# A change to a kernel

A Trainium2 kernel in raw Bass. Each change is traced through the code before it is run; then its result is given, and at the end why.

## The inputs

From the reference program:

~~~python
kernel_name = 'mk_macaron_d2_jaxref_r8_9b4be4'
~~~

The reference program's inputs, by name, type and shape:

~~~text
L0_attn_x: float32 [1, 2048, 128]
L0_attn_log_A: float32 [128, 64]
L0_attn_B_param: float32 [128, 64]
L0_attn_C_param: float32 [128, 64]
L0_attn_D_param: float32 [128]
L0_attn_log_dt: float32 [128]
L0_attn_ln_gamma: float32 [128]
L0_attn_ln_beta: float32 [128]
L0_attn_W_out: float32 [128, 128]
L0_attn_b_out: float32 [128]
L0_ffn_wqkv: float32 [2, 128, 1536]
L0_ffn_q_scale: float32 [2, 64]
L0_ffn_k_scale: float32 [2, 64]
L0_ffn_wo: float32 [2, 512, 128]
L0_ffn_ln_g: float32 [2, 128]
L0_ffn_ln_b: float32 [2, 128]
L0_ffn_w1: float32 [2, 128, 682]
L0_ffn_b1: float32 [2, 682]
L0_ffn_w2: float32 [2, 341, 128]
L0_ffn_b2: float32 [2, 128]
L1_attn_u_w: float32 [256, 128]
L1_attn_u_b: float32 [256]
L1_attn_v_w: float32 [256, 128]
L1_attn_v_b: float32 [256]
L1_attn_o_w: float32 [128, 256]
L1_attn_o_b: float32 [128]
L1_attn_t_zero: float32 [8, 1]
L1_attn_t_pos: float32 [8, 255]
L1_ffn_w_router: float32 [128, 8]
L1_ffn_w1: float32 [8, 128, 512]
L1_ffn_b1: float32 [8, 512]
L1_ffn_w2: float32 [8, 512, 128]
L1_ffn_b2: float32 [8, 128]
~~~

## The kernel

This version passes the check below. Parts that the changes do not touch are left out, as marked.

~~~python
from contextlib import ExitStack
import numpy as np
import concourse.bass as bass
from concourse import mybir
F32 = mybir.dt.float32
BF16 = mybir.dt.bfloat16
U32 = mybir.dt.uint32
I32 = mybir.dt.int32
ALU = mybir.AluOpType
ACT = mybir.ActivationFunctionType
AX = mybir.AxisListType
P = 128
T = 2048
DM = 128
C = 512
NCH = T // C
TILES = C // P
HEADS, DH, WIN = 8, 64, 64
HP = HEADS // 2
# ... lines 20 to 23 left out
L = 64
NL = T // L
NE, MH = 8, 512
MB = MH // P
VW = DH + 1
NT = 2 * T // P + NE - 1
ROW = DM + 1
REGION = T
SLOTS = NE * REGION + (NT + 1) * P
CLEARS = 12
# ... lines 34 to 38 left out
def shape_constants():
# ... lines 40 to 51 left out
    rot = np.stack([np.concatenate([a.T, a.T], 0) for a in qk], 1).astype(f)
# ... lines 53 to 72 left out
    cols = [ident, centre, mean, heads, flip, taps, decays, expert, back,
            np.full((P, 1), LN_EPS), np.full((P, 1), 2.0 ** (SS_SHIFT - 84)),
            np.full((P, 1), 0.5 * SS_SHIFT * LN2), np.zeros((P, 1)),
            earlier, np.ones((P, P)), counts, slots, token, i[:, None], spare]
    return rot, mask.astype(f), np.concatenate(cols, 1).astype(f)
NPRM_A, NPRM_M = 4, 9
WA_COLS = 3 * INNER + HP * DM + NPRM_A
WM_COLS = 2 * HID + 3 * DM + NPRM_M
# ... lines 81 to 87 stand in the diff
        top = [0]
        def cols(n):
            a = arena[:, top[0]:top[0] + n]
            top[0] += n
            return a
        def sem(name):
            return ctx.enter_context(nc.semaphore(name))
        X = cols(T)
        YA, YB = cols(T + 4), cols(T + 4)
        H2 = cols(T)
        ROT = cols(4 * T).rearrange("p (k t) -> p k t", k=4)
        WA, WM = [cols(WA_COLS) for _ in range(2)], [cols(WM_COLS) for _ in range(2)]
        CST = cols(7 * P + 2 * L + NE + 5 + 3 * T // P + NT + 2)
        MASK = cols(T // 2).bitcast(BF16)
        IDENTB = cols(P // 2).bitcast(BF16)
        R = cols(2 * NE * MH)
        SSMP = cols(SSM_COLS + 2 * DM)
# ... lines 105 to 125 left out
        parts = []
        for n in (NS, NS, NS, 1, 1, 1, 1, 1, DM, DM, DM, DM, DM, DM, DM):
            parts.append(SSMP[:, o:o + n])
            o += n
        (log_a, prm_b, prm_c, log_dt, prm_d, ln_gamma, ln_beta, b_out,
         log_a_t, prm_b_t, prm_c_t, log_dt_row, w_out, edt_row, a64_row) = parts
# ... lines 132 to 138 stand in the diff
        HM = cols(3 * C).rearrange("p (k n) -> p k n", k=3)
        YM = cols(T + 4)
        mx, rec = [cols(2 * TILES).rearrange("p (b n) -> p b n", b=2) for _ in range(2)]
# ... lines 142 to 145 left out
        RS = rs
        RAW = H2[:, 0:2 * C].rearrange("p (k n) -> p k n", k=2)
        SWAP = H2[:, 2 * C:4 * C].rearrange("p (k n) -> p k n", k=2)
        ROTV = ROT.rearrange("p (k s) t -> p k s t", k=2)
        o = 0
        KP = R[:, o:o + HP * (WIN + C)].rearrange("p (h n) -> p h n", h=HP)
# ... lines 152 to 200 left out
        ZEROS = YM[:, 4:4 + SLOTS * ROW // P // CLEARS]
        bank01 = ctx.enter_context(nc.psum_tensor("bank01", [P, 2 * C], F32))
        bank = [bank01[:, 0:C], bank01[:, C:2 * C]]
        bank += [ctx.enter_context(nc.psum_tensor(f"bank{i}", [P, C], F32)) for i in range(2, 8)]
        kernel_dram = nc.dram_tensor("ssm_kernel", [P, 2 * L - 1], F32, kind="Internal")
# ... lines 206 to 215 stand in the diff
            "mask_done", "pool_init", "x_ffn", "x_ssm", "x_unit")]
        e_exp, e_prod, e_done, u_mm, u_evac, state_mm, state_evac, state_scan = [sem(n) for n in (
            "e_exp", "e_prod", "e_done", "u_mm", "u_evac", "state_mm", "state_evac", "state_scan")]
        y_mm, y_evac, yt_mm, yt_evac, wout_mm, ssm_sum = [sem(n) for n in (
            "y_mm", "y_evac", "yt_mm", "yt_evac", "wout_mm", "ssm_sum")]
        router_mm, route_dve, router_exp, rank_mm, rank_dve, xtok_mm, xtok_done, rows_zero, rows_cleared, rows_out = [sem(n) for n in (
            "router_mm", "route_dve", "router_exp", "rank_mm", "rank_dve", "xtok_mm", "xtok_done", "rows_zero", "rows_cleared", "rows_out")]
        map_dve, xt_mm, xt_done, w1_done, dst_done, y_done, diag_done = [sem(n) for n in (
            "map_dve", "xt_mm", "xt_done", "w1_done", "dst_done", "y_done", "diag_done")]
        rows_in, outs_out, outs_in = [[sem(f"{n}_{b}") for b in range(4)] for n in ("rows_in", "outs_out", "outs_in")]
        rms_sq, rms_mm, rms_sqrt, rms_dve, xn_done, uv_mm, uv_silu, gated, uo_mm, unit_sum = [sem(n) for n in (
            "rms_sq", "rms_mm", "rms_sqrt", "rms_dve", "xn_done", "uv_mm", "uv_silu", "gated", "uo_mm", "unit_sum")]
        ln_cen, ln_sq, ln_var, ln_log, ln_rstd, ln_mid, ln_out = [sem("ln_" + n) for n in (
            "cen", "sq", "var", "log", "rstd", "mid", "out")]
        mlp_out, yb_ready = sem("mlp_out"), sem("yb_ready")
        copied, swap_in, rs_out, rs_in = sem("copied"), sem("swap_in"), sem("rs_out"), sem("rs_in")
        proj, cos_done, sin_done, rot_sum, halo, sq_done, ss_mm, ss_log, ss_rstd, unit_done = [sem(n) for n in (
            "proj", "cos_done", "sin_done", "rot_sum", "halo", "sq_done", "ss_mm", "ss_log", "ss_rstd", "unit_done")]
        v_mm, v_evac, s_mm, s_max, s_sub, pt_mm, pt_evac, o_mm, o_rec, o_norm = [sem(n) for n in (
            "v_mm", "v_evac", "s_mm", "s_max", "s_sub", "pt_mm", "pt_evac", "o_mm", "o_rec", "o_norm")]
        ot_mm, ot_evac, wo_mm = sem("ot_mm"), sem("ot_evac"), sem("wo_mm")
        mn_cen, mn_sq, mn_var, mn_log, mn_rstd, mn_mid, mn_out = [sem("mn_" + n) for n in (
            "cen", "sq", "var", "log", "rstd", "mid", "out")]
        g_mm, a_mm, gl_done, hm_done, w2_mm = [sem(n) for n in (
            "g_mm", "a_mm", "gl_done", "hm_done", "w2_mm")]
        h_mm, h_gelu, o2_mm, acc_mm, x_moe = [sem(n) for n in ("h_mm", "h_gelu", "o2_mm", "acc_mm", "x_moe")]
        def need(eng, s, n):
            eng.wait_ge(s, n + CREDIT)
        def give_credit(eng, mine):
            for s in mine:
                eng.sem_inc(s, CREDIT)
        plan, norms, seen = [], 0, {"F": 0, "S": 0, "M": 0, "U": 0}
        for kind in stages:
            plan.append((kind, norms, seen[kind]))
            norms += {"F": 1, "S": 2, "M": 1, "U": 1}[kind] * NCH
            seen[kind] += 1
        def uses(b, run, t):
# ... lines 253 to 259 stand in the diff
                eng.wait_ge(x_ffn, NCH * (run + 1))
            elif kind == "S":
                eng.wait_ge(x_ssm, NCH)
            elif kind == "M":
                eng.wait_ge(x_moe, NCH * (run + 1))
            else:
                eng.wait_ge(x_unit, NCH)
        def after(eng, s, n):
            if n > 0:
                eng.wait_ge(s, n)
        def bank2_read(eng, run, s):
# ... lines 271 to 316 stand in the diff
            for k, (kind, norm0, run) in enumerate(plan):
                if kind == "F":
                    for step in range(STEPS):
                        n = STEPS * run + step
                        sp.wait_ge(copied, 2 * n + 2)
                        after(sp, sin_done, n)
                        for part in range(4):
                            to, frm = part * 32, (part ^ 1) * 32
                            sp.dma_start(SWAP[to:to + 32], RAW[frm:frm + 32]).then_inc(swap_in, 16)
# ... lines 326 to 335 left out
                if kind == "S":
                    x_whole(sp, k)
                    sp.dma_start(E[0:L], ins["log_a_row"].partition_broadcast(L)).then_inc(e_in, 16)
                    sp.wait_ge(kt_done, 1)
                    sp.dma_start(kernel_dram.ap(), KC).then_inc(kernel_out, 16)
                    sp.wait_ge(kernel_out, 16)
                    sp.dma_start(TG[0:L], bass.AP(kernel_dram.ap().tensor, 0, [[1, L], [2 * L - 1, DM], [1, L]])).then_inc(toeplitz_in, 16)
                if kind == "M":
                    x_whole(sp, k)
                    sp.dma_start(WR, ins["mwr"]).then_inc(moe_s_in, 16)
                    sp.dma_start(MB1, ins["mb1"]).then_inc(moe_s_in, 16)
                    sp.dma_start(MB2, ins["mb2"].partition_broadcast(P)).then_inc(moe_s_in, 16)
# ... lines 348 to 351 left out
                    for t in range(NT):
# ... lines 353 to 357 left out
                        sp.dma_start(XG[:, t % 4], rows_dram.ap()[bass.ds(row, P), :]).then_inc(rows_in[t % 4], 16)
# ... lines 359 to 364 left out
                if kind == "U":
                    x_whole(sp, k)
                    sp.dma_start(WU, ins["unit"]).then_inc(unit_in, 16)
            x_whole(sp, len(plan))
            sp.dma_start(out, X).then_inc(x_out, 16)
            sp.wait_ge(x_out, 16)
        @block.tensor
        def _(pe):
# ... lines 373 to 379 left out
            def norm(src, n0, ready):
                for c in range(NCH):
                    ready(c)
                    centred(src, c)
                    if c:
                        variance(n0, c - 1)
                variance(n0, NCH - 1)
            def ffn(norm0, run):
                def project(s, n):
                    hp, c, d = s % HP, s // HP % NCH, s // (HP * NCH)
                    if d == 0:
# ... lines 391 to 396 stand in the diff
                        w0 = k * INNER + hp * P
                        mm(bank[k], w_qkv[d][:, w0:w0 + P], src, start=True, stop=True).then_inc(proj, 1)
                def transpose_out(s, n, at):
                    pe.wait_ge(o_norm, 2 * n + 2)
                    bank7_read(pe, run, at)
                    for t in range(TILES):
                        last = nc.tensor.transpose(bank[7][:, t * P:(t + 1) * P], ON[:, n % 2, t], ident)
# ... lines 404 to 409 stand in the diff
                def scores(s, n):
                    hp = s % HP
                    pe.wait_ge(unit_done, n + 1)
                    for w in range(2 * TILES):
                        r0, c0 = WIN * (w % 2), P * (w // 2)
                        for to, frm, width in ([(0, WIN, WIN), (WIN, 0, WIN)] if w % 2 == 0 else [(0, 0, P)]):
                            for e in range(2):
                                p0 = e * DH
                                last = mm(bank[3 + e][r0:r0 + WIN, c0 + to:c0 + to + width],
                                          QF[p0:p0 + DH, w * WIN:(w + 1) * WIN],
                                          KP[p0:p0 + DH, hp, w * WIN + frm:w * WIN + frm + width],
                                          start=False, stop=True, skip_group_check=True)
                    last.then_inc(s_mm, 1)
                def values(s, n):
                    hp, g = s % HP, 2 * NCH * run + s // HP
                    after(pe, o_norm, 2 * n)
                    if hp == 0:
                        pe.wait_ge(v_carry, 2 * g + 2)
                        pe.wait_ge(v_shift, g + 1)
                    for e in range(2):
                        pe.wait_ge(pt_evac, 2 * n + e + 1)
                        for w in range(2 * TILES):
                            t, r0 = w // 2, WIN * (w % 2)
                            last = mm(bank[5 + e][r0:r0 + WIN, t * VW:(t + 1) * VW], PRT[:, e, w * WIN:(w + 1) * WIN],
                                      (VS if w % 2 == 0 else V)[:, t, 2 * hp + e, :], start=True, stop=True)
                        last.then_inc(o_mm, 1)
# ... lines 436 to 442 left out
                def project_v(g, s):
                    d, c, gg = g // NCH, g % NCH, 2 * NCH * run + g
                    for t in range(TILES):
# ... lines 446 to 453 stand in the diff
                            pe.wait_ge(v_evac, TILES * gg + t - 1)
# ... lines 455 to 457 left out
                def transpose_scores(s, n):
                    for e in range(2):
                        pe.wait_ge(s_sub, 2 * n + e + 1)
                        for t in range(TILES):
                            last = nc.tensor.transpose(bank[3 + e][:, t * P:(t + 1) * P], PR[:, e, t * P:(t + 1) * P], ident)
                        last.then_inc(pt_mm, 1)
                def output(g, s):
                    d, gg = g // NCH, 2 * NCH * run + g
                    pe.wait_ge(ot_evac, HP * (gg + 1))
                    for hp in range(HP):
                        last = mm(bank[7][:], w_o[d][:, hp], OT[:, hp], start=(hp == 0), stop=(hp == HP - 1))
                    last.then_inc(wo_mm, 1)
# ... lines 470 to 477 stand in the diff
                    else:
                        bank2_read(pe, run, s)
                    pe.wait_ge(mn_sq, gg + 1)
                    mm(bank[2][:], mean, MSQ, start=True, stop=True).then_inc(mn_var, 1)
# ... lines 482 to 487 stand in the diff
                        elif s < STEPS:
                            pe.wait_ge(ss_log, STEPS * run + s + 1)
                        else:
                            bank2_read(pe, run, s)
# ... lines 492 to 499 stand in the diff
                def mlp_output(g, s):
                    d, gg = g // NCH, 2 * NCH * run + g
                    pe.wait_ge(hm_done, 3 * gg + 3)
                    if s < STEPS:
                        pe.wait_ge(ss_log, STEPS * run + s + 1)
                    else:
                        bank2_read(pe, run, s)
# ... lines 507 to 540 stand in the diff
                    if q >= 4:
# ... lines 542 to 556 left out
                pe.wait_ge(toeplitz_in, 16)
# ... lines 558 to 575 left out
            def mixture(norm0, moe):
# ... lines 577 to 597 left out
                pe.wait_ge(moe_s_in, 48 * (moe + 1))
# ... lines 599 to 609 left out
                pe.wait_ge(moe_w_in, 32)
# ... lines 611 to 656 left out
            def unit(norm0):
                pe.wait_ge(unit_in, 16)
# ... lines 659 to 663 left out
                for c in range(NCH + 1):
# ... lines 665 to 670 left out
                    if c:
# ... lines 672 to 676 left out
                                      start=(k == 0), stop=(k == 1))
# ... lines 678 to 688 stand in the diff
                    ssm(norm0)
                elif kind == "M":
                    mixture(norm0, run)
                elif kind == "U":
                    unit(norm0)
        @block.scalar
        def _(act):
# ... lines 696 to 712 left out
            def norm(n0):
                for c in range(NCH):
                    norm_square(n0, c)
                    if c:
                        norm_root(n0, c - 1)
                norm_root(n0, NCH - 1)
            def ffn(run):
                def evacuate_scores(n):
                    for e in range(2):
                        act.wait_ge(pt_mm, 2 * n + e + 1)
                        after(act, o_mm, 2 * (n - 1) + e + 1)
                        A(PRT[:, e], bank[3 + e][:], ACT.Exp, bias=zero_c).then_inc(pt_evac, 1)
                def copy_out(s, n):
# ... lines 726 to 731 stand in the diff
                    after(act, ss_mm, n)
                    act.wait_ge(proj, 2 * n + 2)
                    A(SQ, bank01[:], ACT.Square).then_inc(sq_done, 1)
                def evacuate_out(s, n):
                    act.wait_ge(ot_mm, n + 1)
                    after(act, wo_mm, n // HP)
                    A(OT[:, s % HP], bank[7][:], ACT.Copy).then_inc(ot_evac, 1)
                def inverse_norm(n):
# ... lines 740 to 742 left out
                    after(act, rs_out, 16 * n)
                    A(SRSTD, SLOG, ACT.Exp, scale=-0.5, bias=unshift_c).then_inc(ss_rstd, 1)
# ... lines 745 to 750 stand in the diff
                    after(act, o_mm, 2 * HP * gg)
                    A(VS[WIN:P, 0], V[WIN:P, TILES - 1], ACT.Copy).then_inc(v_carry, 1)
                    act.wait_ge(v_carry, 2 * gg + 1)
# ... lines 754 to 758 left out
                    A(VS[WIN:P, 1:TILES], V[WIN:P, 0:TILES - 1], ACT.Copy).then_inc(v_carry, 1)
                def mlp_norm(gg):
                    act.wait_ge(mn_cen, gg + 1)
                    A(MSQ, bank[7][:], ACT.Square).then_inc(mn_sq, 1)
                    act.wait_ge(mn_var, gg + 1)
                    A(MLT, bank[2][:], ACT.Ln, bias=eps_c).then_inc(mn_log, 1)
# ... lines 765 to 789 stand in the diff
                A(edt, log_dt, ACT.Exp, bias=zero_c).then_inc(table_act, 1)
                A(a_t[L:P], log_a_t[L:P], ACT.Exp, bias=zero_c[L:P]).then_inc(table_act, 1)
                A(edt_row, log_dt_row, ACT.Exp, bias=zero_c).then_inc(table_act, 1)
# ... lines 793 to 801 left out
            def ssm(norm0):
                A(a64_row[L:P], a_t[L:P], ACT.Exp, scale=float(L), bias=zero_c[L:P]).then_inc(table_act, 1)
                act.wait_ge(e_in, 16)
# ... lines 805 to 869 left out
            def unit(norm0):
                act.wait_ge(unit_in, 16)
# ... lines 872 to 879 left out
                for c in range(NCH):
                    if c >= 2:
                        act.wait_ge(uo_mm, c - 1)
# ... lines 883 to 888 stand in the diff
                if kind == "S" and k:
# ... lines 890 to 898 stand in the diff
                elif kind == "S":
                    norm(norm0 + NCH)
                    ssm(norm0)
                elif kind == "M":
# ... lines 903 to 908 left out
        def _(dve):
            TT = nc.vector.tensor_tensor
            STT = nc.vector.scalar_tensor_tensor
# ... lines 912 to 917 left out
            def small_tables():
                dve.wait_ge(ssm_in, 16)
                TT(cb, prm_c, prm_b, ALU.mult).then_inc(table_dve, 1)
                TT(cb_t[L:P], prm_c_t[L:P], prm_b_t[L:P], ALU.mult).then_inc(table_dve, 1)
                dve.wait_ge(table_dve, 2)
                dve.wait_ge(table_act, 4)
                nc.vector.tensor_scalar(a_c, a_c, edt, -1.0, ALU.mult, ALU.mult).then_inc(table_dve, 1)
                nc.vector.tensor_scalar(cb, cb, edt, None, ALU.mult).then_inc(table_dve, 1)
                STT(out=a_t[L:P], in0=a_t[L:P], scalar=-1.0, in1=edt_row[L:P], op0=ALU.mult, op1=ALU.mult).then_inc(table_dve, 1)
                TT(cb_t[L:P], cb_t[L:P], edt_row[L:P], ALU.mult).then_inc(table_dve, 1)
            def tables():
                nc.vector.memset(KC[:, L:2 * L - 1], 0.0)
                taps_at = lambda b: slice(KTN * b, KTN * b + KTN)
                for b in range(L // KTN + 1):
# ... lines 932 to 935 left out
                    if b:
# ... lines 937 to 940 left out
                        nc.vector.tensor_reduce(KC[:, taps_at(b - 1)], v, AX.X, ALU.add).then_inc(kt_sum, 1)
                dve.wait_ge(kt_sum, L // KTN)
                TT(KC[:, L - 1:L], KC[:, L - 1:L], prm_d, ALU.add).then_inc(kt_done, 1)
# ... lines 944 to 953 left out
            def affine(gain, bias):
                def write(c, n):
# ... lines 956 to 960 left out
                    nc.vector.tensor_scalar(H2[:, c * C:(c + 1) * C], buf, gain, bias, ALU.mult, ALU.add).then_inc(ln_out, 1)
                return write
            def ffn(run):
                by_row = lambda a: a.rearrange("p (t k) -> p t k", t=TILES)
                def normalise(s, n):
                    hp = s % HP
                    dve.wait_ge(rs_in, 32 * (n + 1))
# ... lines 968 to 975 stand in the diff
                    for e in range(2):
                        nc.vector.tensor_reduce(mx[:, e], by_row(bank[3 + e][:]), AX.X, ALU.max).then_inc(s_max, 1)
# ... lines 978 to 983 stand in the diff
                    after(dve, pt_mm, 2 * n)
                    for e in range(2):
                        dve.wait_ge(s_max, 2 * n + e + 1)
                        TT(by_row(PR[:, e]), by_row(bank[3 + e][:]), wide(mx[:, e], P), ALU.subtract).then_inc(s_sub, 1)
                def divide(n):
                    o = [bank[5 + e][:, 0:TILES * VW].rearrange("p (t n) -> p t n", n=VW) for e in range(2)]
                    after(dve, ot_mm, n - 1)
                    for e in range(2):
                        dve.wait_ge(o_mm, 2 * n + e + 1)
                        nc.vector.reciprocal(rec[:, e].unsqueeze(2), o[e][:, :, DH:VW]).then_inc(o_rec, 1)
                    for e in range(2):
                        dve.wait_ge(o_rec, 2 * n + e + 1)
                        TT(ON[:, n % 2, :, e * DH:(e + 1) * DH], o[e][:, :, 0:DH], wide(rec[:, e], DH), ALU.mult).then_inc(o_norm, 1)
# ... lines 997 to 1002 stand in the diff
                    STT(out=HM[0:m, j], in0=bank[7][0:m, :], scalar=prm[0:m, 2 + j:3 + j], in1=GL[0:m, j],
                        op0=ALU.add, op1=ALU.mult).then_inc(hm_done, 1)
                def shift_v(gg):
                    dve.wait_ge(v_evac, TILES * (gg + 1))
                    nc.vector.tensor_scalar(VS[0:WIN], V[0:WIN], 1.0, None, ALU.mult).then_inc(v_shift, 1)
# ... lines 1008 to 1015 left out
                def mlp_residual(g, gg):
# ... lines 1017 to 1019 left out
                    if run == 0 and g == 0 and "M" in stages:
                        dve.wait_ge(rows_cleared, CLEARS * 16)
                    for p0, p1, shift in halves:
                        frm = slice(c + shift, c + shift + C)
                        to = YM[p0:p1, frm] if g < NCH else XT2[p0:p1]
                        last = STT(out=to, in0=bank[2][p0:p1, :], scalar=prm[p0:p1, 8:9], in1=YB[p0:p1, frm],
                                   op0=ALU.add, op1=ALU.add)
                    last.then_inc(mlp_out, 1)
                    if g >= NCH:
                        dve.wait_ge(mlp_out, gg + 1)
                        STT(out=X[:, c:c + C], in0=XT2, scalar=0.5, in1=X[:, c:c + C], op0=ALU.mult, op1=ALU.add).then_inc(x_ffn, 1)
                def mlp_norm(g, gg):
                    prm = prm_m[g // NCH]
                    dve.wait_ge(mn_rstd, gg + 1)
                    TT(MSQ, bank[7][:], MLT, ALU.mult).then_inc(mn_mid, 1)
# ... lines 1035 to 1072 stand in the diff
                nc.vector.tensor_copy(A64[L:P], wide(a64_row[L:P], NL)).then_inc(ssm_sum, 1)
                dve.wait_ge(ssm_sum, 1)
# ... lines 1075 to 1081 left out
                for q in range(8):
# ... lines 1083 to 1085 left out
                    if q % 4 == 3:
# ... lines 1087 to 1089 left out
                        nc.vector.tensor_tensor_scan(flat(UH), flat(A64), flat(SS), 0.0, ALU.mult, ALU.add).then_inc(state_scan, 1)
                for q in range(NCH):
                    c = slice(q * C, (q + 1) * C)
                    dve.wait_ge(wout_mm, q + 1)
                    STT(out=SSO[:, c], in0=bank[q][:], scalar=b_out, in1=YB[:, c], op0=ALU.add, op1=ALU.add).then_inc(ssm_sum, 1)
                    dve.wait_ge(ssm_sum, 4 + q)
                    TT(X[:, c], X[:, c], SSO[:, c], ALU.add).then_inc(x_ssm, 1)
            def mixture(norm0, moe):
# ... lines 1098 to 1103 left out
                part = lambda c, m: bank[4 + c][:, m * w:(m + 1) * w].rearrange("p (t e) -> p t e", e=NE)
# ... lines 1105 to 1145 left out
                def update(c):
                    cc = slice(c * C, (c + 1) * C)
                    dve.wait_ge(acc_mm, NCH * moe + c + 1)
                    STT(out=X[:, cc], in0=bank[6 + c % 2][:], scalar=0.5, in1=X[:, cc], op0=ALU.mult, op1=ALU.add).then_inc(x_moe, 1)
# ... lines 1150 to 1186 left out
                dve.wait_ge(moe_w_in, 32)
# ... lines 1188 to 1196 left out
                def out_bias(t, g):
# ... lines 1198 to 1200 left out
                    TT(YO[:, t % 4], bank[4 + t % 2][:, 0:DM], MB2[:, bass.ds(expert[t] * DM, DM)], ALU.add).then_inc(y_done, 1)
                def destination(t, g):
# ... lines 1203 to 1205 left out
                    STT(out=DST[:, t % 4:t % 4 + 1], in0=XG[:, t % 4, DM:DM + 1], scalar=VALID[:, t:t + 1],
                        in1=SPARE[:, t:t + 1], op0=ALU.mult, op1=ALU.add).then_inc(dst_done, 1)
# ... lines 1208 to 1222 left out
            def unit():
                for c in range(NCH):
                    r = H2[:, c * C:(c + 1) * C]
                    dve.wait_ge(rms_sqrt, c + 1)
                    nc.vector.tensor_scalar(r, r, 1e-8, None, ALU.add).then_inc(rms_dve, 1)
# ... lines 1228 to 1231 left out
                for c in range(NCH + 1):
# ... lines 1233 to 1237 left out
                    if c:
                        cc, b = slice((c - 1) * C, c * C), (c - 1) % 2
                        dve.wait_ge(uo_mm, c)
                        STT(out=lt[:, b], in0=bank[4 + b][:], scalar=WU[:, 6 * P + 6:6 * P + 7], in1=YB[:, cc],
                            op0=ALU.add, op1=ALU.add).then_inc(unit_sum, 1)
                        dve.wait_ge(unit_sum, c)
                        TT(X[:, cc], X[:, cc], lt[:, b], ALU.add).then_inc(x_unit, 1)
            dve.wait_ge(cst_in, 16)
            affines = 0
            for k, (kind, norm0, run) in enumerate(plan):
                if kind == "F":
                    nc.vector.memset(YA[DH:P, 0:1], 0.0)
                if kind != "M":
                    norm_chunks(norm0, shifted if kind == "F" else plain)
                if k == 0:
# ... lines 1253 to 1260 stand in the diff
                    ffn(run)
                elif kind == "S":
# ... lines 1263 to 1265 left out
                    ssm(norm0)
# ... lines 1267 to 1271 left out
        def _(pool):
            def mixture(moe):
                pool.wait_ge(rows_cleared, CLEARS * 16)
                for c in range(NCH):
# ... lines 1276 to 1278 left out
                    for t in range(c * TILES, (c + 1) * TILES):
                        for j in range(2):
                            nc.gpsimd.indirect_dma_start(
                                out=rows_dram.ap(), out_offset=bass.IndirectOffsetOnAxis(ap=SLOT[:, t, j:j + 1], axis=0),
                                in_=XTOK[:, j, t], in_offset=None).then_inc(rows_out, 16)
                for t in range(NT):
                    g = moe * NT + t
                    pool.wait_ge(dst_done, g + 1)
                    pool.wait_ge(y_done, g + 1)
# ... lines 1288 to 1293 stand in the diff
            for k, (kind, norm0, run) in enumerate(plan):
                if kind == "M":
                    mixture(run)
                if kind == "S":
                    if "M" in stages:
                        pool.wait_ge(rows_cleared, CLEARS * 16)
# ... lines 1300 to 1311 left out
                if k:
                    x_whole(pool, k)
                nc.gpsimd.memset(KP, 0.0).then_inc(pool_init, 1)
# ... lines 1315 to 1333 stand in the diff
    a = {k: np.asarray(v) for k, v in inputs.items()}
    rot, mask, cst = shape_constants()
    col = lambda v: v.reshape(-1, 1)
    half = DH // 2
    wa, wm = [], []
# ... lines 1339 to 1355 left out
    ssm = np.concatenate([la, b_, c_, col(a["L0_attn_log_dt"]), col(a["L0_attn_D_param"]), col(a["L0_attn_ln_gamma"]),
# ... lines 1357 to 1374 left out
    ins = {k[3:]: nc.dram_tensor(k, v.shape, F32, kind="ExternalInput").ap() for k, v in arrays.items()}
# ... lines 1376 to 1379 left out
~~~

## The check

Each version is built for the chip and then run in the instruction-level simulator with its race detector on. The run must end, and the outputs must be finite and agree with the reference within bounds. A version can fail by a data race, a semaphore race, a deadlock, NaN or inf, wrong values, a read of memory that it has not written, or a refusal by the build. The simulator fills memory that was never written with NaN and refuses most reads of bytes that still belong to an earlier tile.

## Change 1, to the kernel above

~~~diff
--- before.py
+++ after.py
@@ -81,7 +81,7 @@
 SSM_COLS = 3 * NS + 5 + 3 * DM + DM + DM
 ROUTE_STEPS, RANK_STEPS, MAP_STEPS = 10, 8, 23
 STEPS = HP * 2 * NCH
-ROUNDS = STEPS + HP + 3
+ROUNDS = STEPS + 2 * HP
 def macaron_kernel(nc, ins, out, stages="FSFMUM"):
     with ExitStack() as ctx:
         arena = ctx.enter_context(nc.sbuf_tensor("arena", [P, 53200], F32))
@@ -132,7 +132,8 @@
         HC = cols(C)
         ta, tb = cols(C), cols(C)
         rs, sq, lt = [cols(2 * C).rearrange("p (b n) -> p b n", b=2) for _ in range(3)]
-        TA, TB, PR, PRT = [cols(2 * C).rearrange("p (k n) -> p k n", k=2) for _ in range(4)]
+        TA = cols(4 * C).rearrange("p (b k n) -> p b k n", b=2, k=2)
+        TB, PR, PRT = [cols(2 * C).rearrange("p (k n) -> p k n", k=2) for _ in range(3)]
         QF, HN, MSQ, MLT, XT2 = [cols(C) for _ in range(5)]
         ON = cols(2 * C).rearrange("p (b t n) -> p b t n", b=2, t=TILES)
         OT = cols(HP * C).rearrange("p (h n) -> p h n", h=HP)
@@ -206,10 +207,12 @@
         rstd_dram = nc.dram_tensor("rstd", [2, 8, C // 2], F32, kind="Internal")
         rows_dram = nc.dram_tensor("moe_rows", [SLOTS, ROW], F32, kind="Internal")
         outs_dram = nc.dram_tensor("moe_outs", [2 * T + NT * P, DM], F32, kind="Internal")
-        x_in, cst_in, rot_in, mask_in, ssm_in, kernel_out, toeplitz_in, e_in = [sem(n) for n in (
-            "x_in", "cst_in", "rot_in", "mask_in", "ssm_in", "kernel_out", "toeplitz_in", "e_in")]
-        wa_in, wm_in, v_carry, v_shift, moe_w_in, moe_s_in, unit_in, x_out = [sem(n) for n in (
-            "wa_in", "wm_in", "v_carry", "v_shift", "moe_w_in", "moe_s_in", "unit_in", "x_out")]
+        cst_in, mask_in, ssm_in, kernel_out, toeplitz_in, e_in = [sem(n) for n in (
+            "cst_in", "mask_in", "ssm_in", "kernel_out", "toeplitz_in", "e_in")]
+        x_in, rot_in = [[sem(f"{n}_{c}") for c in range(NCH)] for n in ("x_in", "rot_in")]
+        wa_in, wm_in = [[sem(f"{n}_{d}") for d in range(2)] for n in ("wa_in", "wm_in")]
+        v_carry, v_shift, moe_w_in, moe_s_in, unit_in, x_out = [sem(n) for n in (
+            "v_carry", "v_shift", "moe_w_in", "moe_s_in", "unit_in", "x_out")]
         table_dve, table_act, kt_prod, kt_weighed, kt_sum, kt_exp, kt_done, gt_prod, gt_exp, gt_done = [sem(n) for n in (
             "table_dve", "table_act", "kt_prod", "kt_weighed", "kt_sum", "kt_exp", "kt_done", "gt_prod", "gt_exp", "gt_done")]
         mask_done, pool_init, x_ffn, x_ssm, x_unit = [sem(n) for n in (
@@ -253,7 +256,8 @@
             return run * len(range(b, NT, 4)) + len(range(b, t, 4))
         def x_whole(eng, k):
             if k == 0:
-                eng.wait_ge(x_in, 16)
+                for c in range(NCH):
+                    eng.wait_ge(x_in[c], 16)
                 return
             kind, _, run = plan[k - 1]
             if kind == "F":
@@ -271,46 +275,37 @@
             for p in range(s - 1, -1, -1):
                 hp, g = p % HP, p // HP
                 if hp == 0 and 0 <= g - 2 < 2 * NCH:
+                    return eng.wait_ge(mn_log, 2 * NCH * run + g - 1)
+                if hp == 1 and 0 <= g - 2 < 2 * NCH:
                     return eng.wait_ge(gl_done, 3 * (2 * NCH * run + g - 1))
-                if hp == 1 and g < 2 * NCH:
+                if hp == 2 and g < 2 * NCH:
                     return eng.wait_ge(v_evac, TILES * (2 * NCH * run + g + 1))
-                if hp == 2 and 0 <= g - 2 < 2 * NCH:
+                if hp == 3 and 0 <= g - 2 < 2 * NCH:
                     return eng.wait_ge(mlp_out, 2 * NCH * run + g - 1)
-                if hp == 3 and 0 <= g - 1 < 2 * NCH:
-                    return eng.wait_ge(mn_log, 2 * NCH * run + g)
                 if p < STEPS:
                     return eng.wait_ge(ss_log, STEPS * run + p + 1)
         def bank7_read(eng, run, s):
             for p in range(s - 1, -1, -1):
                 hp, g = p % HP, p // HP
                 if hp == 0 and 0 <= g - 2 < 2 * NCH:
+                    return eng.wait_ge(mn_mid, 2 * NCH * run + g - 1)
+                if hp == 1 and 0 <= g - 2 < 2 * NCH:
                     return eng.wait_ge(hm_done, 3 * (2 * NCH * run + g - 1))
-                if hp == 1 and g < 2 * NCH:
+                if hp == 2 and g < 2 * NCH:
                     return eng.wait_ge(v_evac, TILES * (2 * NCH * run + g + 1))
-                if hp == 2 and 0 <= g - 1 < 2 * NCH:
+                if hp == 3 and 0 <= g - 1 < 2 * NCH:
                     return eng.wait_ge(yb_ready, 2 * NCH * run + g)
-                if hp == 3 and 0 <= g - 1 < 2 * NCH:
-                    return eng.wait_ge(mn_mid, 2 * NCH * run + g)
-                if 0 <= p - 3 < STEPS:
-                    return eng.wait_ge(ot_evac, STEPS * run + p - 2)
+                if 0 <= p - 4 < STEPS:
+                    return eng.wait_ge(ot_evac, STEPS * run + p - 3)
         block = ctx.enter_context(nc.Block())
         @block.sync
         def _(sp):
-            sp.dma_start(CST, ins["cst"]).then_inc(cst_in, 16)
-            sp.dma_start(X, ins["x"]).then_inc(x_in, 16)
-            sp.dma_start(WA[0], ins["wa"][0]).then_inc(wa_in, 16)
+            for c in range(NCH):
+                sp.dma_start(X[:, c * C:(c + 1) * C], ins["x"][:, c * C:(c + 1) * C]).then_inc(x_in[c], 16)
+                if c == 0:
+                    sp.dma_start(CST, ins["cst"]).then_inc(cst_in, 16)
+            sp.dma_start(ROT[:, :, 0:C], ins["rot"][:, :, 0:C]).then_inc(rot_in[0], 16)
             sp.dma_start(OT.rearrange("p h n -> p (h n)"), ins["mask"]).then_inc(mask_in, 16)
-            sp.dma_start(SSMP[:, 0:SSM_COLS], ins["ssm"]).then_inc(ssm_in, 16)
-            sp.dma_start(ROT, ins["rot"]).then_inc(rot_in, 16)
-            sp.dma_start(WM[0], ins["wm"][0]).then_inc(wm_in, 16)
-            sp.dma_start(WA[1], ins["wa"][1]).then_inc(wa_in, 16)
-            sp.dma_start(WM[1], ins["wm"][1]).then_inc(wm_in, 16)
-            if "M" in stages:
-                sp.wait_ge(rows_zero, 1)
-                part = SLOTS // CLEARS
-                for k in range(CLEARS):
-                    sp.dma_start(rows_dram.ap()[k * part:(k + 1) * part].rearrange("(p r) n -> p (r n)", p=P),
-                                 ZEROS).then_inc(rows_cleared, 16)
             def load_experts():
                 sp.dma_start(MW1, ins["mw1"]).then_inc(moe_w_in, 16)
                 sp.dma_start(MW2, ins["mw2"]).then_inc(moe_w_in, 16)
@@ -391,6 +386,8 @@
                         need(pe, ln_out, norm0 + NCH)
                     else:
                         pe.wait_ge(mlp_out, 2 * NCH * run + c + 1)
+                    if run == 0 and s % (HP * NCH) == 0:
+                        pe.wait_ge(wa_in[d], 16)
                     after(pe, copied, 2 * n)
                     src = (YA, YM)[d][:, c * C:(c + 1) * C]
                     for k in range(2):
@@ -404,6 +401,8 @@
                     last.then_inc(ot_mm, 1)
                 def masks(s, n):
                     c = s // HP % NCH
+                    if n == 0:
+                        pe.wait_ge(mask_done, 1)
                     after(pe, pt_evac, 2 * n)
                     for e in range(2):
                         mm(bank[3 + e][:], IDENTB, MASK[:, c * C:(c + 1) * C], start=True, stop=False, skip_group_check=True)
@@ -446,8 +445,8 @@
                         if t == 0:
                             pe.wait_ge(ss_log, STEPS * run + s + 1)
                         elif t == 1:
-                            if s >= 3:
-                                pe.wait_ge(ot_evac, STEPS * run + s - 2)
+                            if s >= 4:
+                                pe.wait_ge(ot_evac, STEPS * run + s - 3)
                             else:
                                 bank7_read(pe, run, s)
                         else:
@@ -470,8 +469,8 @@
                 def mlp_norm(g, s):
                     c, gg = g % NCH, 2 * NCH * run + g
                     pe.wait_ge(yb_ready, gg + 1)
-                    if 0 <= s - 3 < STEPS:
-                        pe.wait_ge(ot_evac, STEPS * run + s - 2)
+                    if 0 <= s - 4 < STEPS:
+                        pe.wait_ge(ot_evac, STEPS * run + s - 3)
                     mm(bank[7][:], centre, YB[:, c * C:(c + 1) * C], start=True, stop=True).then_inc(mn_cen, 1)
                     if s < STEPS:
                         pe.wait_ge(ss_log, STEPS * run + s + 1)
@@ -482,6 +481,7 @@
                 def hidden(g, s):
                     d, gg = g // NCH, 2 * NCH * run + g
                     pe.wait_ge(mn_out, gg + 1)
+                    pe.wait_ge(wm_in[d], 16)
                     for j, (k0, m) in enumerate(HBLK):
                         if j:
                             pe.wait_ge(gl_done, 3 * gg + j)
@@ -492,8 +492,8 @@
                         mm(bank[2][0:m, :], w1[d][:, HID + k0:HID + k0 + m], HN, start=True, stop=True).then_inc(g_mm, 1)
                         if j:
                             pe.wait_ge(hm_done, 3 * gg + j)
-                        elif 0 <= s - 3 < STEPS:
-                            pe.wait_ge(ot_evac, STEPS * run + s - 2)
+                        elif 0 <= s - 4 < STEPS:
+                            pe.wait_ge(ot_evac, STEPS * run + s - 3)
                         else:
                             bank7_read(pe, run, s)
                         mm(bank[7][0:m, :], w1[d][:, k0:k0 + m], HN, start=True, stop=True).then_inc(a_mm, 1)
@@ -507,34 +507,32 @@
                     for j, (k0, m) in enumerate(HBLK):
                         last = mm(bank[2][:], w2[d][0:m, j], HM[0:m, j], start=(j == 0), stop=(j == 2))
                     last.then_inc(w2_mm, 1)
-                pe.wait_ge(wa_in, 32)
-                pe.wait_ge(wm_in, 32)
                 for s in range(ROUNDS):
                     n, hp, g = STEPS * run + s, s % HP, s // HP
                     if s < STEPS:
                         project(s, n)
-                    if 0 <= s - 3 < STEPS:
-                        transpose_out(s - 3, n - 3, s)
-                    if 0 <= s - 1 < STEPS:
-                        masks(s - 1, n - 1)
+                    if 0 <= s - 4 < STEPS:
+                        transpose_out(s - 4, n - 4, s)
+                    if 0 <= s - 2 < STEPS:
+                        masks(s - 2, n - 2)
                     if s < STEPS:
                         square_sum(s, n)
-                    if 0 <= s - 1 < STEPS:
-                        scores(s - 1, n - 1)
                     if 0 <= s - 2 < STEPS:
-                        values(s - 2, n - 2)
+                        scores(s - 2, n - 2)
+                    if 0 <= s - 3 < STEPS:
+                        values(s - 3, n - 3)
                     if hp == 0 and 0 <= g - 2 < 2 * NCH:
+                        mlp_norm(g - 2, s)
+                    if hp == 1 and 0 <= g - 2 < 2 * NCH:
                         hidden(g - 2, s)
-                    if hp == 1 and g < 2 * NCH:
+                    if hp == 2 and g < 2 * NCH:
                         project_v(g, s)
-                    if hp == 2 and 0 <= g - 2 < 2 * NCH:
+                    if hp == 3 and 0 <= g - 2 < 2 * NCH:
                         mlp_output(g - 2, s)
-                    if hp == 2 and 0 <= g - 1 < 2 * NCH:
+                    if hp == 3 and 0 <= g - 1 < 2 * NCH:
                         output(g - 1, s)
-                    if hp == 3 and 0 <= g - 1 < 2 * NCH:
-                        mlp_norm(g - 1, s)
-                    if 0 <= s - 1 < STEPS:
-                        transpose_scores(s - 1, n - 1)
+                    if 0 <= s - 2 < STEPS:
+                        transpose_scores(s - 2, n - 2)
             def ssm(norm0):
                 need(pe, ln_out, norm0 + 2 * NCH)
                 for q in range(8):
@@ -678,11 +676,11 @@
                         last.then_inc(uo_mm, 1)
             pe.wait_ge(cst_in, 16)
             for k, (kind, norm0, run) in enumerate(plan):
-                x_whole(pe, k)
+                if k:
+                    x_whole(pe, k)
                 if kind != "M":
-                    norm(X, norm0, lambda c: None)
+                    norm(X, norm0, lambda c: k or pe.wait_ge(x_in[c], 16))
                 if kind == "F":
-                    pe.wait_ge(mask_done, 1)
                     ffn(norm0, run)
                 elif kind == "S":
                     norm(YB, norm0 + NCH, lambda c: need(pe, ln_out, c + (norm0 + 1)))
@@ -726,6 +724,7 @@
                     d = s // (HP * NCH)
                     after(act, swap_in, 64 * n)
                     after(act, cos_done, n)
+                    act.wait_ge(wa_in[d], 16)
                     for k in range(2):
                         A(RAW[:, k], bank[k], ACT.Copy, scale=prm_a[d][:, 2 * k:2 * k + 1]).then_inc(copied, 1)
                 def square(n):
@@ -745,6 +744,7 @@
                 def gate(g, gg):
                     for j, (k0, m) in enumerate(HBLK):
                         act.wait_ge(g_mm, 3 * gg + j + 1)
+                        act.wait_ge(wm_in[g // NCH], 16)
                         A(GL[0:m, j], bank[2][0:m, :], ACT.Gelu, bias=prm_m[g // NCH][0:m, 5 + j:6 + j]).then_inc(gl_done, 1)
                     log_exp_table()
                 def evacuate_v(gg):
@@ -765,25 +765,25 @@
                     act.wait_ge(mn_log, gg + 1)
                     A(MLT, MLT, ACT.Exp, scale=-0.5, bias=zero_c).then_inc(mn_rstd, 1)
                 act.wait_ge(pool_init, 3 * (run + 1))
-                act.wait_ge(wa_in, 32)
-                act.wait_ge(wm_in, 32)
                 for s in range(ROUNDS):
                     n, hp, g = STEPS * run + s, s % HP, s // HP
                     gg = 2 * NCH * run + g
-                    if 0 <= s - 2 < STEPS:
-                        evacuate_scores(n - 2)
+                    if 0 <= s - 3 < STEPS:
+                        evacuate_scores(n - 3)
                     if s < STEPS:
                         square(n)
                         copy_out(s, n)
                         inverse_norm(n)
-                    if 0 <= s - 3 < STEPS:
-                        evacuate_out(s - 3, n - 3)
+                    if 0 <= s - 4 < STEPS:
+                        evacuate_out(s - 4, n - 4)
                     if hp == 0 and 0 <= g - 2 < 2 * NCH:
+                        mlp_norm(gg - 2)
+                    if hp == 1 and 0 <= g - 2 < 2 * NCH:
                         gate(g - 2, gg - 2)
-                    if hp == 1 and g < 2 * NCH:
+                    if hp == 2 and g < 2 * NCH:
                         evacuate_v(gg)
-                    if hp == 3 and 0 <= g - 1 < 2 * NCH:
-                        mlp_norm(gg - 1)
+                    if n == 7:
+                        small_tables()
             def small_tables():
                 act.wait_ge(ssm_in, 16)
                 A(a_c, log_a, ACT.Exp, bias=zero_c).then_inc(table_act, 1)
@@ -883,6 +883,14 @@
                     for k in range(4):
                         act.wait_ge(uv_mm, 4 * c + k + 1)
                         A(UV[:, c % 2, k], bank[k][:], ACT.Silu, bias=WU[:, 6 * P + k:6 * P + k + 1]).then_inc(uv_silu, 1)
+            act.dma_start(WA[0], ins["wa"][0]).then_inc(wa_in[0], 16)
+            act.dma_start(ROT[:, :, C:2 * C], ins["rot"][:, :, C:2 * C]).then_inc(rot_in[1], 16)
+            act.dma_start(WM[0], ins["wm"][0]).then_inc(wm_in[0], 16)
+            act.dma_start(SSMP[:, 0:SSM_COLS], ins["ssm"]).then_inc(ssm_in, 16)
+            for c in range(2, NCH):
+                act.dma_start(ROT[:, :, c * C:(c + 1) * C], ins["rot"][:, :, c * C:(c + 1) * C]).then_inc(rot_in[c], 16)
+            act.dma_start(WA[1], ins["wa"][1]).then_inc(wa_in[1], 16)
+            act.dma_start(WM[1], ins["wm"][1]).then_inc(wm_in[1], 16)
             act.wait_ge(cst_in, 16)
             log_exp_table()
             for k, (kind, norm0, run) in enumerate(plan):
@@ -890,9 +898,8 @@
                     decays_exp()
                 if kind != "M":
                     norm(norm0)
-                if k == 0:
+                if kind == "S" and k == 0:
                     small_tables()
-                if kind == "S" and k == 0:
                     decays_exp()
                 if kind == "F":
                     ffn(run)
@@ -968,8 +975,8 @@
                     dve.wait_ge(rot_sum, n + 1)
                     dve.wait_ge(halo, n + 1)
                     after(dve, s_mm, n)
-                    STT(out=QF, in0=RS[:, 0], scalar=1e12, in1=TA[:, 0], op0=ALU.min, op1=ALU.mult)
-                    STT(out=KP[:, hp, WIN:WIN + C], in0=RS[:, 1], scalar=1e12, in1=TA[:, 1],
+                    STT(out=QF, in0=RS[:, 0], scalar=1e12, in1=TA[:, n % 2, 0], op0=ALU.min, op1=ALU.mult)
+                    STT(out=KP[:, hp, WIN:WIN + C], in0=RS[:, 1], scalar=1e12, in1=TA[:, n % 2, 1],
                         op0=ALU.min, op1=ALU.mult).then_inc(unit_done, 1)
                 def maximum(n):
                     dve.wait_ge(s_mm, n + 1)
@@ -978,6 +985,8 @@
                 def rotate(s, n):
                     c = s // HP % NCH
                     dve.wait_ge(swap_in, 64 * (n + 1))
+                    if run == 0 and s < HP * NCH and s % HP == 0:
+                        dve.wait_ge(rot_in[c], 16)
                     after(dve, rot_sum, n)
                     TT(TB, SWAP, ROTV[:, :, 1, c * C:(c + 1) * C], ALU.mult).then_inc(sin_done, 1)
                 def subtract(n):
@@ -997,6 +1006,7 @@
                 def gate(g, gg, j):
                     k0, m = HBLK[j]
                     prm = prm_m[g // NCH]
+                    dve.wait_ge(wm_in[g // NCH], 16)
                     dve.wait_ge(gl_done, 3 * gg + j + 1)
                     dve.wait_ge(a_mm, 3 * gg + j + 1)
                     after(dve, w2_mm, gg)
@@ -1035,38 +1045,35 @@
                     dve.wait_ge(mn_mid, gg + 1)
                     after(dve, a_mm, 3 * gg)
                     nc.vector.tensor_scalar(HN, MSQ, prm[:, 0:1], prm[:, 1:2], ALU.mult, ALU.add).then_inc(mn_out, 1)
-                dve.wait_ge(wa_in, 32)
-                dve.wait_ge(wm_in, 32)
                 for s in range(ROUNDS):
                     n, hp, g = STEPS * run + s, s % HP, s // HP
                     gg = 2 * NCH * run + g
-                    gating = hp == 0 and 0 <= g - 2 < 2 * NCH
+                    gating = hp == 1 and 0 <= g - 2 < 2 * NCH
+                    if 0 <= s - 2 < STEPS:
+                        normalise(s - 2, n - 2)
                     if 0 <= s - 1 < STEPS:
-                        normalise(s - 1, n - 1)
-                    if hp == 1 and 0 <= g - 2 < 2 * NCH:
+                        rotate(s - 1, n - 1)
+                    if hp == 2 and 0 <= g - 2 < 2 * NCH:
                         gate(g - 2, gg - 2, 2)
-                    if 0 <= s - 1 < STEPS:
-                        maximum(n - 1)
-                        if gating:
-                            subtract(n - 1)
-                    if s < STEPS:
-                        rotate(s, n)
+                    if 0 <= s - 2 < STEPS:
+                        maximum(n - 2)
+                        subtract(n - 2)
                     if gating:
                         gate(g - 2, gg - 2, 0)
-                    elif 0 <= s - 1 < STEPS:
-                        subtract(n - 1)
-                    if 0 <= s - 2 < STEPS:
-                        divide(n - 2)
+                    if 0 <= s - 3 < STEPS:
+                        divide(n - 3)
                     if gating:
                         gate(g - 2, gg - 2, 1)
-                    if hp == 1 and g < 2 * NCH:
+                    if hp == 0 and 0 <= g - 2 < 2 * NCH:
+                        mlp_norm(g - 2, gg - 2)
+                    if hp == 2 and g < 2 * NCH:
                         shift_v(gg)
-                    if hp == 2 and 0 <= g - 2 < 2 * NCH:
+                    if hp == 3 and 0 <= g - 2 < 2 * NCH:
                         mlp_residual(g - 2, gg - 2)
-                    if hp == 2 and 0 <= g - 1 < 2 * NCH:
+                    if hp == 3 and 0 <= g - 1 < 2 * NCH:
                         residual(g - 1, gg - 1)
-                    if hp == 3 and 0 <= g - 1 < 2 * NCH:
-                        mlp_norm(g - 1, gg - 1)
+                    if n == 7:
+                        small_tables()
             def ssm(norm0):
                 need(dve, ln_out, norm0 + 2 * NCH)
                 dve.wait_ge(table_act, 5)
@@ -1253,8 +1260,6 @@
                     dve.wait_ge(mask_in, 16)
                     nc.vector.tensor_copy(MASK, OT.rearrange("p h n -> p (h n)"))
                     nc.vector.tensor_copy(IDENTB, ident).then_inc(mask_done, 1)
-                    small_tables()
-                    dve.wait_ge(rot_in, 16)
                 if kind == "F":
                     for y in (YB, YM):
                         last = nc.vector.memset(y[DH:P, 0:1], 0.0)
@@ -1288,6 +1293,29 @@
                     nc.gpsimd.indirect_dma_start(
                         out=outs_dram.ap(), out_offset=bass.IndirectOffsetOnAxis(ap=DST[:, t % 4:t % 4 + 1], axis=0),
                         in_=YO[:, t % 4], in_offset=None).then_inc(outs_out[t % 4], 16)
+            def cosine(s, n):
+                c = s // HP % NCH
+                if n < HP * NCH and n % HP == 0:
+                    pool.wait_ge(rot_in[c], 16)
+                pool.wait_ge(copied, 2 * n + 2)
+                after(pool, unit_done, n - 1)
+                nc.gpsimd.tensor_tensor(TA[:, n % 2], RAW, ROTV[:, :, 0, c * C:(c + 1) * C], ALU.mult).then_inc(cos_done, 1)
+            def rotated(s, n):
+                hp, c = s % HP, s // HP % NCH
+                after(pool, s_mm, n - HP + 1)
+                if c:
+                    nc.gpsimd.tensor_copy(KP[:, hp, 0:WIN], KP[:, hp, C:C + WIN]).then_inc(halo, 1)
+                else:
+                    nc.gpsimd.memset(KP[:, hp, 0:WIN], 0.0).then_inc(halo, 1)
+                pool.wait_ge(sin_done, n + 1)
+                pool.wait_ge(cos_done, n + 1)
+                nc.gpsimd.tensor_tensor(TA[:, n % 2], TA[:, n % 2], TB, ALU.add).then_inc(rot_sum, 1)
+            def clear_rows(parts):
+                part = SLOTS // CLEARS
+                pool.wait_ge(rows_zero, 1)
+                for i in parts:
+                    nc.gpsimd.dma_start(rows_dram.ap()[i * part:(i + 1) * part].rearrange("(p r) n -> p (r n)", p=P),
+                                        ZEROS).then_inc(rows_cleared, 16)
             if "M" in stages:
                 nc.gpsimd.memset(ZEROS, 0.0).then_inc(rows_zero, 1)
             pool.wait_ge(cst_in, 16)
@@ -1315,19 +1343,13 @@
                 nc.gpsimd.memset(V, 0.0).then_inc(pool_init, 1)
                 pool.wait_ge(pool_init, 3 * run + 2)
                 nc.gpsimd.memset(V[:, :, :, DH:VW], 1.0).then_inc(pool_init, 1)
-                for s in range(STEPS):
-                    n, hp, c = STEPS * run + s, s % HP, s // HP % NCH
-                    pool.wait_ge(copied, 2 * n + 2)
-                    after(pool, unit_done, n)
-                    nc.gpsimd.tensor_tensor(TA, RAW, ROTV[:, :, 0, c * C:(c + 1) * C], ALU.mult).then_inc(cos_done, 1)
-                    if c:
-                        nc.gpsimd.tensor_copy(KP[:, hp, 0:WIN], KP[:, hp, C:C + WIN]).then_inc(halo, 1)
-                    else:
-                        after(pool, s_mm, n - HP + 1)
-                        nc.gpsimd.memset(KP[:, hp, 0:WIN], 0.0).then_inc(halo, 1)
-                    pool.wait_ge(sin_done, n + 1)
-                    pool.wait_ge(cos_done, n + 1)
-                    nc.gpsimd.tensor_tensor(TA, TA, TB, ALU.add).then_inc(rot_sum, 1)
+                for s in range(STEPS + 1):
+                    if s:
+                        rotated(s - 1, STEPS * run + s - 1)
+                    if s < STEPS:
+                        cosine(s, STEPS * run + s)
+                    if run == 0 and "M" in stages and 1 <= s < 1 + CLEARS // 2:
+                        clear_rows((2 * s - 2, 2 * s - 1))
 def kernel(**inputs):
     from concourse.bacc import Bacc
     from concourse.bass_utils import run_bass_kernel_spmd
~~~

### Trace

1. Hunks in order.
- ROUNDS goes from STEPS+HP+3 to STEPS+2*HP: 39 to 40 (HP=4, STEPS=32).
- TA becomes [P,2,2,C], 2C more columns.
- `x_in`, `rot_in` become lists of four; `wa_in`, `wm_in` lists of two. `x_whole` waits on four.
- `bank2_read`, `bank7_read` get new phases: hp0 MLP norm, hp1 hidden, hp2 v, hp3 outputs, `ot_evac` one round later.
- SP loads X by chunk, CST, ROT chunk 0 and mask; ACT issues the rest; Pool issues the row clears.
- PE: `wa_in[d]` in project, `mask_done` in masks, `wm_in[d]` in hidden; attention lags grow by one; bulk waits go.
- ACT: `wa_in[d]` in copy_out, `wm_in` in gate; bulk waits go; small_tables moves to n == 7.
- DVE: TA slot n % 2, `rot_in[c]` in rotate, `wm_in` in gate; bulk waits go; rounds reordered; small_tables at n == 7.
- Pool: cosine, rotated and clear_rows replace the inline loop.

2. Space. Does TA still fit in 53200 columns? Printed allocations: X 2048, YA/YB 4104, H2 2048, ROT 8192, WA 4104, CST 1126, MASK 1024, IDENTB 64, R 8192, HM 1536, YM 2052, mx/rec 16, HC 512, ta/tb 1024, rs/sq/lt 3072, TA 2048, TB/PR/PRT 3072, five of C 2560, ON 1024, OT 2048. That is 49866 columns, 199464 bytes of 212800. WM (HID) and SSMP (NS) depend on lines left out, as do lines 142 to 145. With HID near 341 and NS 64, they add 2150 and 1093, giving 53109 columns, 212436 bytes. That is close, but nothing printed shows an overflow.

3. Rotation buffers. Can cosine(n) overwrite TA while DVE reads it? `after(pool, unit_done, n - 1)` means steps up to n-2 are finished, and n-2 is the last user of slot n % 2. For n=2 it waits for 1, step 0. TB: rotate(n) waits `rot_sum` n. RAW: copy_out waits `cos_done` n and `swap_in` 64n. The halo copy for n reads KP written at n-4; cosine(n) already waited for `unit_done` n-1, which covers it, and `after(pool, s_mm, n - HP + 1)` frees the old halo. Closed.

4. PSUM bank 7. Round 8: transpose_out(4) waits through p=7, hp 3, g=1, `yb_ready` 1; mlp_norm(0) then waits `ot_evac` 5, the count after step 4. Round 9: hp1, p=8 gives `mn_mid` 1. Round 36 has no `ot_evac` wait (s-4=32), but `pe.wait_ge(yb_ready, gg + 1)` = 8 follows output(7) of round 35. Round 37 takes p=36, `mn_mid` 8. Bank 2: round 36 takes p=35, `mlp_out` 7; round 37 takes `mn_log` 8; round 39 skips 38 and takes `gl_done` 24 from round 37. These close by the named counts.

5. Does the new lag deadlock? Round 9: scores(7) need `unit_done` 8, from normalise(7) in DVE round 9, after `rot_sum` 8, which Pool gives in iteration 8 once rotate(7) has run in DVE round 8. hidden waits `hm_done` 2 from DVE gate 1 after divide(6), whose values(6) PE issues before hidden. The third gate comes in DVE round 10 after rotate(9), fed by copy_out(9), which ACT issues before its gate. No cycle among printed lines; the rstd DMAs (326 to 335) are unseen.

6. Row clears. Pool iterations s = 1..6 issue parts 0..11, so `rows_cleared` ends at 192; DVE waits `CLEARS * 16` in round 11 before overwriting YM. ZEROS spans 1806 columns from 4, clear of the column-0 memset. Each DMA is an ordinary Pool DMA. Closed.

7. X, ROT, WA and mask readers. Norm waits `x_in[c]` per chunk on PE. Pool and DVE wait `rot_in[c]` at n = 0, 4, 8, 12; later uses repeat those chunks. project waits `wa_in[d]` at s=0 and 16, before project_v and output of that half; copy_out waits each time. `mask_done` comes before the first mask matmul.

8. WM readers. The removed block on DVE was `dve.wait_ge(wm_in, 32)`. Which DVE instructions read WM? gate has `dve.wait_ge(wm_in[g // NCH], 16)`. mlp_residual of a chunk follows its gates by two rounds. That leaves DVE mlp_norm: `prm = prm_m[g // NCH]`, `dve.wait_ge(mn_rstd, gg + 1)`, then `nc.vector.tensor_scalar(HN, MSQ, prm[:, 0:1], prm[:, 1:2], ...)`. It has waits on `mn_rstd`, `mn_mid` and `a_mm`, none on `wm_in`.

9. Does anything earlier carry that order? Round 8 is the first trip: hp 0, g-2=0. DVE gate(0) first waits `wm_in[0]` in round 9. ACT's wait is in its gate, also round 9. PE's is in hidden, round 9, after `pe.wait_ge(mn_out, gg + 1)`, so it follows the very instruction in question. ACT's mlp_norm uses only `eps_c` and `zero_c`. DVE small_tables in round 7 waits `ssm_in`, and SSMP is issued after WM[0] on the same queue; but the Trainium skill's DMA page says completion is not FIFO per issuing engine, so that wait does not cover WM[0].

10. The second half is plainer. Round 24: g-2=4, prm_m[1] in WM[1]. `act.dma_start(WM[1], ...)` is the last load on that queue, so no later load's semaphore could stand in for it. gate(3) waited `wm_in[0]` only. The first `wm_in[1]` waits are in round 25, on PE, ACT and DVE, all at or after mlp_norm(4). The functions left out are unchanged and could only hold the old single `wm_in`, so they add no such wait.

11. Consequence. The DMA writes WM[0] and WM[1] while DVE's scalar reads of their parameter columns are ordered by no semaphore. In time the loads probably land well before round 8, so the values would likely be right and no NaN seen; the race detector judges order, not luck. Pointer scalars in the instruction are SBUF reads like any other.

12. Weighing. Bank, rotation, clear and round checks closed. Space rests on unseen constants and is only close. The unguarded `prm[:, 0:1]`, `prm[:, 1:2]` read in DVE mlp_norm is unordered with the WM loads on every schedule. The forecast is a data race, met first at round 8, or at round 24 if queue order were credited.

Verdict before the run: it fails with a data race (chance of passing: 9 in 100).

### Result

The version failed with a data race.

~~~text
RaceCondition: Single-core race (core 0)
READ(arena) without proper synchronization with prior op WRITE(arena) that updates wm_in_1 to 16, but this READ only waited on wm_in_1 >= 0. The prior op is SDMA packets on HWDGE queue of Activation (qActDynamicHW) engines 0,1,2,3,4,5,6,7,8,9,10,11,12,13,14,15 (#7 on engine 0).
Prior Instruction I-12154 : ACT DMACopy out=[dt.float32@arena_set+21571:[[53200, 128], [1, 1075]]] in=[dt.float32@in_wm_set+137600:[[1075, 128], [1, 1075]]] queue=qActDynamicHW mode=Copy oob_is_err=True cce_op=AluOpType.bypass single_packet=False ant_dge_precooked=True  update:S[wm_in_1]+=16
Current Instruction I-15957 : DVE TensorScalarPtr wait:S[a_mm]>=12 out=[dt.float32@arena_set+44385:[[53200, 128], [1, 512]]] in=[dt.float32@arena_set+44897:[[53200, 128], [1, 512]], dt.float32@arena_set+22637:[[53200, 128], [1, 1]], dt.float32@arena_set+22638:[[53200, 128], [1, 1]]] op0=AluOpType.mult reverse0=False op1=AluOpType.add reverse1=False apply_transpose=False is_tensor_scalar_addr=False is_scalar_tensor_tensor=False is_tensor_tensor_scan=False negate_second_output=False  update:S[mn_out]++1
~~~

## Trying a fix

Steps 8 to 10 found this. The WRITE is I-12154, the WM[1] load that raises `wm_in_1`; the READ is I-15957, whose `a_mm>=12` is 3 * gg at gg = 4, hence round 24, and whose one-column inputs are `prm[:, 0:1]` and `prm[:, 1:2]`. DVE `mlp_norm` must wait for `wm_in[g // NCH]`.

~~~diff
--- before.py
+++ after.py
@@ -1041,4 +1041,5 @@
                 def mlp_norm(g, gg):
                     prm = prm_m[g // NCH]
+                    dve.wait_ge(wm_in[g // NCH], 16)
                     dve.wait_ge(mn_rstd, gg + 1)
                     TT(MSQ, bank[7][:], MLT, ALU.mult).then_inc(mn_mid, 1)
~~~

The wait stands before both parameter reads and covers each half, so rounds 8 and 24 are both ordered after their loads. Each semaphore gets 16 once and is never lowered, and both loads are issued before ACT enters its rounds, so the wait can always end. No space or count changes. Later DVE reads of the same half follow it. What remains is a fault in the reordered rounds, or in a left-out reader, that this race hid. Chance of passing: 85 in 100.

The patched version passed the check.

The pass bears out the cause for round 24, and the patch cures that race; it was not run on a chip. For WM[0] in round 8 the wait adds no order, since `ssm_in` already covers that load. "`mlp_norm` must wait" is too narrow: a wait in PE's `mlp_norm`, before the matmul that raises `mn_cen`, would order the read too. The split loads and the reordered rounds stay.

## Why change 1 failed

By the Trainium skill's DMA page, data is known to have landed only at the full completion count. Before the change, `dve.wait_ge(wm_in, 32)` ahead of DVE's rounds gave that order for both halves. A chip has the same missing order: a late load would give stale scale and bias, though by round 24 it has likely landed. This was not run on a chip.

The trace in hindsight. The forecast was right. Steps 8 and 10 decided it: the removed bulk wait, then round 24 with WM[1].

Step 9 is false: "so that wait does not cover WM[0]". WM[0] and the SSMP load both span 128 partitions, so k is 16 for each. The DMA page says each engine's increment lands only after every earlier write from that engine. `ssm_in` at 16 therefore covers WM[0], and DVE's `small_tables` waits for it in round 7, before round 8.

Step 11's "ordered by no semaphore" and step 12's "on every schedule" are then false for WM[0] and hold only for WM[1]. Step 12's "met first at round 8" falls too; the first is round 24, which that step named as its alternative.

Step 8's "by two rounds" holds for the first two gates of a chunk only: the third runs in the hp 2 round, one round before `mlp_residual`. The order it argues from still holds.

Step 2 rested on guessed HID and NS. The message's 1075 columns give HID 341, and HN at 44385 fits the 1093 columns of SSMP. The patched version allocates nothing more, and it built and passed.

To carry over. When one bulk wait on loads is split into per-buffer waits, list every instruction on each engine that reads the buffer, per-partition scalar operands included, and find what orders the first of them on each engine after the load: a wait on that engine, or a wait on another engine that it follows through other semaphores. The full count of a later load on the same queue covers an earlier load where its increments come from all the DMA engines of the earlier one.
